# Two attention layers followed by a top-two mixture of experts

A Trainium2 kernel in Tile, and a series of changes to it. Each change is traced through the code, then its result is given.

For each batch, `layer0` runs multi-head attention by head pairs, with score and value matmuls in PSUM, maxima on the vector engine and Exp on the scalar engine, and adds the input, which `residual` turns into token rows by 32 by 32 transposes. `attend` runs a second attention over layer-normed rows. For the first B-1 batches, `dispatch` scatters normed rows into the DRAM tile `group.rows`; in the last batch `experts` walks that tile in blocks of 256 rows, fetching packed weights from `wpack` by indirect DMA and storing results to `group.y`, while `dense` applies all experts to the last batch. `Results` gathers the expert rows, adds them to the saved sums, and `store` transposes each total back to channels. Semaphores are generated from the recorded accesses to tiles, and `tc.issue_after` adds issue order on one engine.

## The inputs

The reference program's inputs, by name, type and shape:

~~~text
x: float32 [8, 256, 32, 32]
L0_conv_w_qkv: float32 [256, 1536]
L0_conv_b_qkv: float32 [1536]
L0_conv_w_out: float32 [512, 256]
L0_conv_b_out: float32 [256]
L1_attn_W: float32 [256, 256]
L1_ffn_router_w: float32 [8, 256]
L1_ffn_w1: float32 [8, 256, 256]
L1_ffn_b1: float32 [8, 256]
L1_ffn_w2: float32 [8, 256, 256]
L1_ffn_b2: float32 [8, 256]
~~~

## The kernel

This version passes the check below. Parts that the changes do not touch are left out, as marked.

~~~python
from contextlib import ExitStack, nullcontext
import concourse.bass as bass
import concourse.tile as tile
from concourse import mybir
from concourse.bass import ts
from concourse.masks import make_identity
from concourse._compat import with_exitstack
from concourse.ap import dram_disjoint_views
F32 = mybir.dt.float32
I32 = mybir.dt.int32
AF = mybir.ActivationFunctionType
ALU = mybir.AluOpType
AX = mybir.AxisListType
BEHIND = mybir.DependencyInfo(mybir.DependencyClass.Sync, mybir.DependencyReason.DATA)
@with_exitstack
def kernel_body(
    ctx: ExitStack,
    tc: tile.TileContext,
    x: bass.AP,
    w_qkv: bass.AP,
    b_qkv: bass.AP,
    w_out: bass.AP,
# ... lines 23 to 30 left out
):
    nc = tc.nc
    P = 128
    B, C, S = x.shape
    E, D, FF = w1.shape
    INNER = w_out.shape[0]
    DK = 64
    SCALE = DK ** (-0.5)
    NCC = C // P
    NT = S // P
    NH2 = S // 512
    NPAIR = INNER // P
    NFC = FF // P
    GROUPS = [list(range(B - 1))]
    R = 2
    BR = R * P
    WROW = NCC * FF + NFC * D + NFC + D
    NWB = 3
    NXB = NWB + 1
    SQ = 32
    NQ = P // SQ
    DQ = D // NQ
    RUN = BR // SQ
    dram = ctx.enter_context(tc.tile_pool(name="dram", bufs=1, space=bass.MemoryType.DRAM))
    const = ctx.enter_context(tc.tile_pool(name="const", bufs=1))
    one = ctx.enter_context(tc.tile_pool(name="one", bufs=1))
    two = ctx.enter_context(tc.tile_pool(name="two", bufs=2))
    four = ctx.enter_context(tc.tile_pool(name="four", bufs=4))
    expp = ctx.enter_context(tc.tile_pool(name="expp", bufs=6))
    small = ctx.enter_context(tc.tile_pool(name="small", bufs=6))
    rowp = ctx.enter_context(tc.tile_pool(name="rowp", bufs=3))
    keep = ctx.enter_context(tc.tile_pool(name="keep", bufs=8))
    ps_big = ctx.enter_context(tc.tile_pool(name="ps_big", bufs=3, space=bass.MemoryType.PSUM))
    ps_acc = ctx.enter_context(tc.tile_pool(name="ps_acc", bufs=2, space=bass.MemoryType.PSUM))
    def big(name):
        return ps_big.tile([P, 1024], F32, tag="big", name=name)
    def acc(name):
        return ps_acc.tile([P, 512], F32, tag="acc", name=name)
    scrap = const.tile([P, 512], F32, name="scrap")
# ... lines 70 to 73 left out
    def load_x(b):
        xT = two.tile([P, NCC, S], F32, tag="xT", name=f"xT_{b}")
        nc.sync.dma_start(xT, x[b].rearrange("(cc p) s -> p cc s", p=P))
        return xT
    wqkv = const.tile([P, NCC, 3, INNER], F32, name="wqkv")
    w_raw = one.tile([P, NCC, 3 * INNER], F32, tag="res", name="w_raw")
    next_x = two.tile([P, NCC, S], F32, tag="xT", name="xT_0")
# ... lines 81 to 91 left out
    b_rows = two.tile([NPAIR, 2, P], F32, tag="xb", name="b_rows")
# ... lines 93 to 97 left out
    b_v = const.tile([P, INNER], F32, name="b_v")
# ... lines 99 to 101 left out
    wo = const.tile([P, NPAIR, C], F32, name="wo")
    nc.sync.dma_start(wo, w_out.rearrange("(g p) c -> p g c", p=P))
    b_o = const.tile([P, C], F32, name="b_o")
    nc.sync.dma_start(b_o, b_out.partition_broadcast(P))
    W_rows = two.tile([P, NCC, D], F32, tag="tr", name="W_rows")
    nc.gpsimd.dma_start(W_rows, W.rearrange("(ec p) d -> p ec d", p=P))
    r_rows = two.tile([E, D], F32, tag="hb", name="r_rows")
    nc.gpsimd.dma_start(r_rows, router_w)
    b1_rows = four.tile([E * NFC, P], F32, tag="vs", name="b1_rows")
    nc.gpsimd.dma_start(b1_rows, b1.rearrange("e (fc p) -> (e fc) p", p=P))
    ident = const.tile([P, P], F32, name="ident")
    make_identity(nc, ident)
    rank = const.tile([P, NT, E], F32, name="rank")
    for e in range(E):
        nc.gpsimd.memset(rank[:, :, e : e + 1], float(E - e))
    e_iota = const.tile([P, E], F32, name="e_iota")
    nc.gpsimd.iota(
        e_iota, [[1, E]], base=0, channel_multiplier=0, allow_small_or_imprecise_dtypes=True
    )
    NBMAX = max(2 * len(g) * S // BR + E - 1 for g in GROUPS)
    b_iota = const.tile([P, NBMAX], F32, name="b_iota")
    nc.gpsimd.iota(
        b_iota, [[1, NBMAX]], base=0, channel_multiplier=0, allow_small_or_imprecise_dtypes=True
    )
    p_iota = const.tile([P, 1], F32, name="p_iota")
    nc.gpsimd.iota(
        p_iota, [[1, 1]], base=0, channel_multiplier=1, allow_small_or_imprecise_dtypes=True
    )
    ones = const.tile([P, P], F32, name="ones")
    nc.gpsimd.memset(ones, 1.0)
    before = const.tile([P, P], F32, name="before")
    nc.gpsimd.affine_select(
        before,
        ones,
        pattern=[[1, P]],
        base=0,
        channel_multiplier=-1,
        compare_op=ALU.is_gt,
        fill=0.0,
    )
    later = const.tile([P, E, NT], F32, name="later")
    nc.gpsimd.memset(later, 1.0)
    nc.gpsimd.memset(later[:, :, 0:1], 0.0)
    wpack = dram.tile([E * P, WROW], F32, name="wpack")
    wbs = [const.tile([P, WROW], F32, name=f"wb_{i}") for i in range(NWB)]
# ... lines 147 to 149 left out
    b_qk = const.tile([P, 2, NPAIR], F32, name="b_qk")
    nc.vector.tensor_copy(b_qk.rearrange("p t g -> p (t g)"), ps[:, : 2 * NPAIR])
    b_qks = const.tile([P, 2, NPAIR], F32, name="b_qks")
# ... lines 153 to 160 left out
    WT = const.tile([P, NCC, D], F32, name="WT")
    nc.vector.tensor_copy(WT.rearrange("p dc e -> p (dc e)"), ps)
    ps = acc("ps_r")
    for dc in range(NCC):
        nc.tensor.transpose(ps[:, ts(dc, E)], r_rows[:, ts(dc, P)], ident[:E, :E])
    NG, GC = 4, P // 4
    rT = const.tile([P, NCC, GC], F32, name="rT")
    nc.vector.memset(rT, 0.0)
    nc.vector.tensor_copy(rT[:, :, :E], ps[:, : NCC * E].rearrange("p (dc e) -> p dc e", e=E))
    ps = acc("ps_b1")
    nc.tensor.transpose(ps[:, : E * NFC], b1_rows, ident[: E * NFC, : E * NFC])
    b1T = const.tile([P, E * NFC], F32, name="b1T")
    nc.vector.tensor_copy(b1T, ps[:, : E * NFC])
    NB = NT // NH2
    def bcast(t, n):
        return t.unsqueeze(2).to_broadcast([P, NT, n])
    class Norm:
        def __init__(self, t, dst, eps, name):
            self.t, self.dst, self.eps, self.name = t, dst, eps, name
            self.mv = small.tile([P, NT, 2], F32, tag="mv", name=f"mv_{name}")
            self.rstd = small.tile([P, NT], F32, tag="rstd", name=f"rstd_{name}")
        def blocks(self, first, end):
            t, mv, rstd = self.t, self.mv, self.rstd
            for i in range(first, end):
                st = small.tile(
# ... lines 186 to 188 left out
                nc.vector.bn_aggr(mv[:, i, :], st)
            some = rstd[:, first:end]
            nc.vector.tensor_scalar_add(some, mv[:, first:end, 1], self.eps)
            nc.scalar.activation(some, some, AF.Sqrt)
# ... lines 193 to 203 left out
    def layer_norm(t, dst, eps, name):
        return Norm(t, dst, eps, name).blocks(0, NT)
    def to_channels(t, dst, name):
        for cc in range(NCC):
            pt = big(f"pt_{name}_{cc}")
            for i in range(NT):
                nc.tensor.transpose(pt[:, ts(i, P)], t[:, i, ts(cc, P)], ident)
            copied = nc.vector.tensor_copy(dst[:, cc, :], pt)
        return copied
    def prepare():
# ... lines 214 to 216 left out
        def fill(group):
            per = E * group.cap // (2 * P)
            return [
                nc.sync.dma_start(
                    group.rows.rearrange("(p c r) d -> p c (r d)", p=P, r=2)[:, c : c + 32],
                    zero.unsqueeze(1).to_broadcast([P, 32, 2 * D]),
                )
                for c in range(0, per, 32)
            ]
        first = fill(groups[0])[0]
        with tc.issue_after(first.ins):
            pack()
    def pack():
        wp = wpack.rearrange("(e p) c -> e p c", p=P)
        src = w1.rearrange("e (k cc c) f -> k cc e c f", k=NQ, c=SQ)
        for k in range(NQ):
            for cc in range(NCC):
                nc.sync.dma_start(wp[:, ts(k, SQ), ts(cc, FF)], src[k, cc])
        at = NCC * FF
        for fc in range(NFC):
            nc.sync.dma_start(
                wp[:, :, at + fc * D : at + (fc + 1) * D],
                w2.rearrange("e (fc p) d -> fc e p d", p=P)[fc],
            )
        at += NFC * D
        nc.sync.dma_start(
            wpack.rearrange("(e p) c -> p e c", p=P)[:, :, at : at + NFC],
            b1T.rearrange("p (e fc) -> p e fc", fc=NFC),
        )
        at += NFC
        for e in range(E):
            nc.sync.dma_start(wp[e, :, at : at + D], b2[e].partition_broadcast(P))
    evicted = {}
    def evict(dst, pq, g, t, scalar):
        scale = SCALE if t == 0 else 1.0
        if scalar:
            return nc.scalar.activation(
                dst, pq, AF.Identity, bias=b_qks[:, t, g : g + 1], scale=scale
            )
        return nc.vector.tensor_scalar(
            dst, pq, b_qk[:, t, g : g + 1], scale, ALU.add, ALU.mult
        )
    def project(b, xT, g, t, scalar=False):
        pq = big(f"pqk_{b}_{g}_{t}")
        dst = two.tile([P, S], F32, tag=f"qk{t}", name=f"qk{t}_{b}_{g}")
# ... lines 262 to 274 left out
    def project_pair(b, xT, g):
        pq = big(f"pqk_{b}_{g}")
        dsts, left = [], []
        for t in range(2):
            dst = two.tile([P, S], F32, tag=f"qk{t}", name=f"qk{t}_{b}_{g}")
# ... lines 280 to 294 left out
    class Begin:
        def __init__(self, b, xT):
            self.b, self.xT = b, xT
            self.v = None
            self.qks = [[]]
            self.todo = list(range(NT))
        def values(self, n, single=False):
            b = self.b
            if self.v is None:
                self.v = one.tile([P, NT, INNER], F32, tag="v", name=f"v_{b}")
# ... lines 305 to 321 left out
        def project(self, scalar):
            t = len(self.qks[0])
            self.qks[0].append(project(self.b, self.xT, 0, t, scalar))
        def at(self, place):
            if place == "norm 1" or place == "norm 2":
                self.project(True)
            self.values(1)
        def all(self):
            for _ in range(3):
                self.values(2)
            for _ in range(2):
                self.project(False)
        def rest(self):
            assert len(self.todo) == 2
            self.values(2, single=True)
    def nothing(*_):
        pass
    def load_squares(b):
        xs = one.tile([P, C // SQ, NH2, P], F32, tag="xa", name=f"xs_{b}")
        src = x[b].rearrange("(g c) (n a k) -> a n c g k", c=SQ, n=NH2, a=NQ)
        for a in range(NQ):
            for n in range(NH2):
                nc.sync.dma_start(xs[ts(a, SQ), :, n, :], src[a, n])
        return xs
    def residual(b, xs):
        t1 = one.tile([P, NT, C], F32, tag="t1", name=f"t1_{b}")
        for n in range(NH2):
            nc.vector.transpose(
                t1[:, ts(n, NB), :].rearrange("p i (g c) -> p i g c", c=SQ),
                xs[:, :, n, :].rearrange("p g (i t) -> p i g t", i=NB),
            )
        nc.gpsimd.tensor_add(t1, t1, b_o.unsqueeze(1).to_broadcast([P, NT, C]))
        return t1
    def layer0(b, xT, begun, routing, xs):
        v, qks = begun.v, begun.qks
        array = None
        res = one.tile([P, NPAIR, S], F32, tag="res", name=f"res_{b}")
        steps = [(g, j) for g in range(NPAIR) for j in range(NT)]
        LAG = 2
        PROJECT = [(0, 3), *((g, 1) for g in range(1, NPAIR - 1))]
        seconds, turned = {}, {}
        relay = nc.gpsimd if b == 0 else nc.sync
        pss, firsts, nmaxes, exps, sums, vss = {}, {}, {}, {}, {}, {}
        po, copied, counted = None, None, None
        def score(at, h, n):
            g, j = steps[at]
# ... lines 368 to 381 left out
        def first_max(at, h):
            g, j = steps[at]
            nmax = small.tile([P, 1], F32, tag="nmax1", name=f"nmax1_{b}_{g}_{j}_{h}")
            firsts[at, h] = nc.vector.tensor_reduce(
                nmax, pss[at, h][:, ts(0, 512)], AX.X, ALU.max, negate=True
            )
            nmaxes[at, h] = nmax
        def second_max(at, h):
            g, j = steps[at]
            nmax = small.tile([P, 1], F32, tag="nmax", name=f"nmax_{b}_{g}_{j}_{h}")
# ... lines 392 to 401 left out
        def soften(at, h):
            g, j = steps[at]
            if h == 0:
                sums[at] = small.tile([P, 2], F32, tag="sums", name=f"sums_{b}_{g}_{j}")
            ex = expp.tile([P, 1024], F32, tag="exps", name=f"ex_{b}_{g}_{j}_{h}")
# ... lines 407 to 415 left out
        def divide(at):
            g, j = steps[at]
            rs = small.tile([P, 2], F32, tag="rs", name=f"rs_{b}_{g}_{j}")
            nc.vector.reciprocal(rs, sums.pop(at))
            vs = four.tile([P, 2, DK], F32, tag="vs", name=f"vs_{b}_{g}_{j}")
            divided = nc.vector.tensor_mul(
                vs,
                v[:, j, ts(g, P)].rearrange("p (h d) -> p h d", d=DK),
                rs.unsqueeze(2).to_broadcast([P, 2, DK]),
            )
            vss[at] = vs
            return divided
        def gather_values(at, turn):
# ... lines 429 to 433 left out
            for half in range(2):
                keys = ts(half, DK)
                n = (half + turn) % 2
                for h in range(2):
# ... lines 438 to 444 left out
                    if h == 0 and (j > 0 or turn > 0):
                        tc.add_manual_dep(mm.ins, past[1 - half].ins.name, BEHIND)
                turned[half] = relay.nop()
                tc.add_manual_dep(turned[half].ins, mm.ins.name, BEHIND)
            if turn == 0:
                return mm
            vss.pop(at)
            for h in range(2):
                exps.pop((at, h))
            if j == NT - 1:
                copied = [
                    nc.scalar.copy(
                        res[:, g, ts(n, 512)].rearrange("c (i a t) -> c i a t", i=NB, a=NQ),
                        po[n].rearrange("c (a i t) -> c i a t", i=NB, a=NQ),
                    )
                    for n in range(NH2)
                ]
            return mm
        last = len(steps) - 1
        def share(behind=None):
            try:
                return routing.send(behind)
            except StopIteration:
                return None
        for at in range(last + LAG + 1):
            g, j = steps[min(at, last)]
            early = at > LAG and j == 1 and (g, j) not in PROJECT
            if at <= last:
                with tc.issue_after(counted.ins) if counted else nullcontext():
                    score(at, 0, 0)
            if 0 < at <= last + 1:
                with tc.issue_after(counted.ins) if counted else nullcontext():
                    score(at - 1, 1, 1)
                second_max(at - 1, 1)
                soften(at - 1, 1)
            if at >= LAG:
                with tc.issue_after(counted.ins) if counted else nullcontext():
                    gather_values(at - LAG, 0)
                counted = None
            if at <= last:
                with tc.issue_after(seconds[1].ins) if 1 in seconds else nullcontext():
                    first_max(at, 0)
                score(at, 0, 1)
                score(at, 1, 0)
                second_max(at, 0)
                if not early:
                    soften(at, 0)
                with tc.issue_after(seconds[0].ins):
                    ahead = divide(at - 1) if at > 0 else seconds[0]
                with tc.issue_after(ahead.ins):
                    first_max(at, 1)
            elif at == last + 1:
                evicted["divided"] = divide(last)
            if at == 0:
                begun.rest()
                share()
            if at >= LAG:
                array = gather_values(at - LAG, 1)
            if early:
                with tc.issue_after(copied[0].ins), tc.issue_after(copied[1].ins):
                    soften(at, 0)
            if at <= last and (g, j) in PROJECT:
                with tc.issue_after(firsts[at, 1].ins), tc.issue_after(array.ins):
                    share(firsts[at, 1])
                    pair, pq, mm = project_pair(b, xT, g + 1)
                qks.append(pair)
                if (g, j) == PROJECT[-1]:
                    with tc.issue_after(firsts[at, 1].ins):
                        t1 = residual(b, xs)
                if g == 0:
                    with tc.issue_after(mm.ins), tc.issue_after(firsts[at, 1].ins):
                        counted = share(pq)
                if b == B - 1 and (g, j) == PROJECT[-1]:
                    with tc.issue_after(firsts[at, 1].ins):
                        plan(groups[0])
            elif at <= last and (g, j) > PROJECT[1]:
                share(firsts[at, 1])
        for _ in routing:
            pass
        for i in range(NT):
            pr = acc(f"pr_{b}_{i}")
            for g in range(NPAIR):
                nc.tensor.matmul(
                    pr[:, :C], res[:, g, ts(i, P)], wo[:, g, :], start=(g == 0), stop=(g == NPAIR - 1)
                )
            nc.vector.tensor_add(t1[:, i, :], pr[:, :C], t1[:, i, :])
        return t1
    def attend(b, t1, fill, tick=nothing):
        n1 = one.tile([P, NT, D], F32, tag="n", name=f"n1_{b}")
        layer_norm(t1, n1, 1e-5, f"a{b}")
        fill("norm 1")
        nT = one.tile([P, NCC, S], F32, tag="nT", name=f"nT_{b}")
        to_channels(n1, nT, f"n1_{b}")
        fill("normed 1")
        xa = one.tile([P, NCC, S], F32, tag="xa", name=f"xa_{b}")
        for ec in range(NCC):
            px = big(f"px_{b}_{ec}")
            for dc in range(NCC):
                for n in range(NH2):
                    nc.tensor.matmul(
# ... lines 545 to 552 left out
        def scores(i):
# ... lines 554 to 563 left out
            nmax = small.tile([P, 1], F32, tag="nmax", name=f"nmax_{b}_{i}")
            tick(("max", i), nc.vector.tensor_reduce(nmax, psc, AX.X, ALU.max, negate=True))
            ex = expp.tile([P, 1024], F32, tag="exps", name=f"ex1_{b}_{i}")
            ssum = small.tile([P, 1], F32, tag="ssum", name=f"ssum_{b}_{i}")
            nc.scalar.activation(ex, psc, AF.Exp, bias=nmax, scale=1.0, accum_out=ssum)
            return ex, ssum
        def turn(i, ex):
            sq = expp.tile([P, S], F32, tag="exps", name=f"sq_{b}_{i}")
            nc.vector.transpose(sq, ex)
            aT = expp.tile([P, S], F32, tag="exps", name=f"aT_{b}_{i}")
            to = aT.rearrange("p (m a q) -> p a m q", a=NQ, q=SQ)
            since = sq.rearrange("p (m k q) -> p k m q", k=NQ, q=SQ)
            for a in range(NQ):
                for k in range(NQ):
                    move = nc.sync.dma_start if (a + k) % 2 else nc.scalar.copy
                    move(to[ts(k, SQ), a], since[ts(a, SQ), k])
            return [aT[:, ts(m, P)] for m in range(NT)]
        def turn_now(i, ex):
            pt = big(f"pa_{b}_{i}")
            for m in range(NT):
                nc.tensor.transpose(pt[:, ts(m, P)], ex[:, ts(m, P)], ident)
            aT = two.tile([P, S], F32, tag="tr", name=f"aT_{b}_{i}")
            nc.vector.tensor_copy(aT, pt)
            return [aT[:, ts(m, P)] for m in range(NT)]
        def mix(i, aT, ssum):
# ... lines 589 to 594 left out
            rs = small.tile([P, 1], F32, tag="rs1", name=f"rs1_{b}_{i}")
# ... lines 596 to 618 left out
    def logits(b, nT):
# ... lines 620 to 630 left out
        lT = two.tile([P, n], F32, tag="hb", name=f"lT_{b}")
        nc.scalar.copy(lT, pl[:, :n])
        return lT
    def gates(b, lT):
        def tmp(tag):
            return small.tile([P, NT, E], F32, tag=tag, name=f"{tag}_{b}", bufs=1)
        def col(tag):
            return small.tile([P, NT], F32, tag=tag, name=f"{tag}_{b}", bufs=1)
# ... lines 639 to 656 left out
        nc.vector.tensor_mul(p, p, bcast(z, E))
        def first_of_max(src, tag):
            top, best = col(f"{tag}_top"), col(f"{tag}_best")
            hot = tmp(f"{tag}_hot")
            nc.vector.tensor_reduce(top, src, AX.X, ALU.max)
            nc.vector.tensor_tensor(hot, src, bcast(top, E), ALU.is_equal)
            nc.vector.tensor_mul(hot, hot, rank)
            nc.vector.tensor_reduce(best, hot, AX.X, ALU.max)
            nc.vector.tensor_tensor(hot, hot, bcast(best, E), ALU.is_equal)
            return top, hot
# ... lines 667 to 674 left out
        gate = keep.tile([P, 2, NT], F32, tag="gate", name=f"gate_{b}")
# ... lines 676 to 678 left out
    class Group:
        def __init__(self, n, items):
            self.n, self.items = n, items
            self.cap = len(items) * S
            self.nb = 2 * self.cap // BR + E - 1
            self.rows = dram.tile([E * self.cap, D], F32, name=f"rows_{n}")
            self.views = dram_disjoint_views(self.rows, 2 * NT * len(items))
            self.y = dram.tile([self.nb * BR, D], F32, name=f"y_{n}")
            self.sums = [dram.tile([P, NT, D], F32, name=f"sums_{b}") for b in items]
            self.counts = None
            self.kept = {}
    groups = [Group(n, items) for n, items in enumerate(GROUPS)]
    def normed(b, t2, fill, tick=nothing, norm=None):
        if norm is None:
            n2 = one.tile([P, NT, D], F32, tag="n", name=f"n2_{b}")
# ... lines 694 to 698 left out
        nT = one.tile([P, NCC, S], F32, tag="nT", name=f"n2T_{b}")
# ... lines 700 to 704 left out
    def dispatch(b, n2, l, group):
        gate, hots = yield from gates(b, l)
        def tmp(tag):
            return small.tile([P, NT, E], F32, tag=tag, name=f"{tag}_{b}", bufs=1)
# ... lines 709 to 718 left out
        cn = small.tile([P, 2, NT, E], F32, tag="d_cn", name=f"d_cn_{b}", bufs=1)
        nc.vector.tensor_copy(cn.rearrange("p t i e -> p (t i e)"), pcn[:, : 2 * NT * E])
        yield counted
        per = small.tile([P, E, NT], F32, tag="d_per", name=f"d_per_{b}", bufs=1)
        nc.vector.tensor_copy(per, cn[:, 1].rearrange("p i e -> p e i"))
        upto = small.tile([P, E, NT], F32, tag="d_upto", name=f"d_upto_{b}", bufs=1)
# ... lines 725 to 735 left out
        counts = keep.tile([P, E], F32, tag="counts", name=f"counts_{b}")
# ... lines 737 to 746 left out
        for k in range(2):
# ... lines 748 to 750 left out
            row = keep.tile([P, NT], F32, tag=f"row{k}", name=f"row{k}_{b}")
            nc.vector.tensor_reduce(row, sel, AX.X, ALU.add)
            nc.vector.tensor_mul(sel, hot, e_iota.unsqueeze(1).to_broadcast([P, NT, E]))
            exp = keep.tile([P, NT], F32, tag=f"exp{k}", name=f"exp{k}_{b}")
            nc.vector.tensor_reduce(exp, sel, AX.X, ALU.add)
            to = small.tile([P, NT], F32, tag="d_to", name=f"d_to_{b}_{k}", bufs=2)
            nc.vector.scalar_tensor_tensor(to, exp, float(group.cap), row, ALU.mult, ALU.add)
            kept.append((row, exp))
            at = small.tile([P, NT], I32, tag=f"d_at{k}", name=f"d_at{k}_{b}", bufs=1)
# ... lines 760 to 762 left out
        for k in range(2):
            for i in range(NT):
# ... lines 765 to 772 left out
                if behind is not None:
                    tc.add_manual_dep(scatter.ins, behind.ins.name, BEHIND)
    def plan(group):
# ... lines 776 to 778 left out
        def tmp(tag, shape, dtype=F32):
            return small.tile([P, *shape], dtype, tag=tag, name=f"{tag}_{n}", bufs=1)
# ... lines 781 to 793 left out
        first = keep.tile([P, E], F32, tag="first", name=f"first_{n}", bufs=2)
        nc.vector.tensor_sub(first, ends, blocks)
        mine = tmp("p_mine", [nb, E])
        of = b_iota[:, :nb].unsqueeze(2).to_broadcast([P, nb, E])
        nc.vector.tensor_tensor(
            mine, of, ends.unsqueeze(1).to_broadcast([P, nb, E]), ALU.is_ge
        )
        e_of = tmp("p_e", [nb])
        nc.vector.tensor_reduce(e_of, mine, AX.X, ALU.add)
        nc.vector.tensor_scalar_min(e_of, e_of, float(E - 1))
        nc.vector.tensor_tensor(
            mine,
            e_of.unsqueeze(2).to_broadcast([P, nb, E]),
            e_iota.unsqueeze(1).to_broadcast([P, nb, E]),
            ALU.is_equal,
        )
        base = tmp("p_base", [E])
        nc.vector.tensor_scalar_mul(base, first, -float(BR))
        work = tmp("p_work", [nb, E])
        lo, hi = tmp("p_lo", [nb]), tmp("p_hi", [nb])
        nc.vector.tensor_mul(work, mine, base.unsqueeze(1).to_broadcast([P, nb, E]))
        nc.vector.tensor_reduce(lo, work, AX.X, ALU.add)
        nc.vector.scalar_tensor_tensor(lo, b_iota[:, :nb], float(BR), lo, ALU.mult, ALU.add)
        nc.vector.tensor_scalar_min(lo, lo, float(cap - BR))
        nc.vector.scalar_tensor_tensor(lo, e_of, float(cap), lo, ALU.mult, ALU.add)
        row_at = keep.tile([P, NBMAX], I32, tag="row_at", name=f"row_at_{n}", bufs=2)
        nc.vector.tensor_copy(row_at[:, :nb], lo)
        nc.vector.tensor_scalar(hi, e_of, float(P), p_iota, ALU.mult, ALU.add)
        same = tmp("p_same", [nb])
        nc.vector.tensor_tensor(
            same[:, NXB:], e_of[:, NXB:], e_of[:, : nb - NXB], ALU.is_equal
        )
        nc.vector.scalar_tensor_tensor(
            hi[:, NXB:], same[:, NXB:], float(E * P), hi[:, NXB:], ALU.mult, ALU.add
        )
        w_at = keep.tile([P, NBMAX], I32, tag="w_at", name=f"w_at_{n}", bufs=2)
        nc.vector.tensor_copy(w_at[:, :nb], hi)
        group.first = first
        group.where = row_at, w_at
    def places(group):
        first = group.first
        for b in group.items:
            gate, kept = group.kept[b]
            ats = []
            for k, (row, exp) in enumerate(kept):
                hot = small.tile([P, NT, E], F32, tag="d_sel", name=f"p_hot_{b}_{k}", bufs=1)
                nc.vector.tensor_tensor(
                    hot,
                    exp.unsqueeze(2).to_broadcast([P, NT, E]),
                    e_iota.unsqueeze(1).to_broadcast([P, NT, E]),
                    ALU.is_equal,
                )
                nc.vector.tensor_mul(
                    hot, hot, first.unsqueeze(1).to_broadcast([P, NT, E])
                )
                to = small.tile([P, NT], F32, tag="d_to", name=f"p_to_{b}_{k}", bufs=2)
                nc.vector.tensor_reduce(to, hot, AX.X, ALU.add)
                nc.vector.scalar_tensor_tensor(to, to, float(BR), row, ALU.mult, ALU.add)
                at = keep.tile([P, NT], I32, tag=f"yat{k}", name=f"yat{k}_{b}")
                nc.vector.tensor_copy(at, to)
                ats.append(at)
            group.kept[b] = gate, ats
    def experts(group, behind):
        n = group.n
        row_at, w_at = group.where
        loads = []
        wbs_x = [*wbs, one.tile([P, WROW], F32, tag="v", name="wb_x")]
        def fetch(b):
            wb = wbs_x[b % NXB]
            nc.gpsimd.indirect_dma_start(
                out=wb[:, :],
                out_offset=None,
                in_=wpack[:, :],
                in_offset=bass.IndirectOffsetOnAxis(ap=w_at[:, b : b + 1], axis=0),
                bounds_check=E * P - 1,
                oob_is_err=False,
            )
            xr = rowp.tile([P, RUN, DQ], F32, tag="xr", name=f"xr_{n}_{b}")
            with tc.issue_after(loads[-1].ins) if loads else nullcontext():
                at = nc.sync.value_load(
                    row_at[0:1, b : b + 1], min_val=0, max_val=E * group.cap - BR
                )
            mine = group.rows[bass.ds(at, BR), :].rearrange("(s t) (k d) -> k t s d", s=RUN, k=NQ)
            for k in range(NQ):
                loads.append(nc.sync.dma_start(xr[ts(k, SQ)], mine[k]))
            return xr
        def turned(b, xr):
            xb = two.tile([P, NCC, BR], F32, tag="xb", name=f"xb_{n}_{b}")
            with tc.issue_after(behind.ins):
                nc.vector.transpose(
                    xb.rearrange("p cc (s t) -> p s cc t", t=SQ),
                    xr.rearrange("p s (cc c) -> p s cc c", c=SQ),
                )
            return xb
        def hidden(b, xb):
            wb = wbs_x[b % NXB]
            ph = big(f"ph_{n}_{b}")
            for fc in range(NFC):
                for dc in range(NCC):
                    nc.tensor.matmul(
                        ph[:, ts(fc, BR)],
                        wb[:, dc * FF + fc * P : dc * FF + (fc + 1) * P],
                        xb[:, dc, :],
                        start=(dc == 0),
                        stop=(dc == NCC - 1),
                    )
            hT = two.tile([P, NFC, BR], F32, tag=f"qk{b % 2}", name=f"hb_{n}_{b}")
            at = NCC * FF + NFC * D
            for fc in range(NFC):
                nc.scalar.activation(
                    hT[:, fc, :],
                    ph[:, ts(fc, BR)],
                    AF.Gelu,
                    bias=wb[:, at + fc : at + fc + 1],
                    scale=1.0,
                )
            return hT
        def collect(b, hT):
            wb = wbs_x[b % NXB]
            py = acc(f"pe_{n}_{b}")
            at = NCC * FF
            for r in range(R):
                for fc in range(NFC):
                    nc.tensor.matmul(
                        py[:, ts(r, D)],
                        hT[:, fc, ts(r, P)],
                        wb[:, at + fc * D : at + (fc + 1) * D],
                        start=(fc == 0),
                        stop=(fc == NFC - 1),
                    )
            at += NFC * D + NFC
            yb = two.tile([P, R, D], F32, tag="yb", name=f"yb_{n}_{b}")
            added = nc.vector.tensor_add(
                yb,
                py.rearrange("p (r d) -> p r d", d=D),
                wb[:, at : at + D].unsqueeze(1).to_broadcast([P, R, D]),
            )
            nc.sync.dma_start(group.y[ts(b, BR), :].rearrange("(r p) d -> p r d", r=R), yb)
            if b == NXB:
                with tc.issue_after(added.ins):
                    places(group)
        rows, hiddens = {}, {}
        for b in range(group.nb + 3):
            if b - 2 in rows:
                hiddens[b - 2] = hidden(b - 2, rows.pop(b - 2))
            if b < group.nb:
                rows[b] = fetch(b)
            if b - 1 in rows:
                rows[b - 1] = turned(b - 1, rows.pop(b - 1))
            if b - 3 in hiddens:
                collect(b - 3, hiddens.pop(b - 3))
    class Results:
        SLOTS = 8
        PLACES = {
# ... lines 948 to 950 left out
            ("mixed", 0): (4, 2, 0),
            **{("mixed", i): (3, 2, 1 if i > 2 else 0) for i in range(1, 7)},
            "gates": (3, 3, 0),
            ("dense", 0): (1, 3, 2),
# ... lines 955 to 961 left out
        def __init__(self, group):
            self.group = group
            self.units = [(b, i) for b in group.items for i in range(NT)]
            self.yks = [
                two.tile([P, self.SLOTS // 2, 2, D], F32, tag="xT", name=f"yk_{n}")
                for n in range(2)
            ]
            self.sent, self.added = 0, 0
            self.pairs, self.totals = [], []
            self.whole = []
        def slot(self, at):
            return self.yks[at // (self.SLOTS // 2) % 2][:, at % (self.SLOTS // 2)]
        def load(self, n):
            b = self.group.items[n]
            if n % 2 == 0:
                self.pair = one.tile(
                    [P, 2, NT, D], F32, tag=("v", "res")[n // 2 % 2], name=f"o_{b}"
                )
            self.totals.append(self.pair[:, n % 2])
            nc.sync.dma_start(self.totals[n], self.group.sums[n])
        def gather(self, behind=None):
# ... lines 983 to 988 left out
            for k in range(2):
# ... lines 990 to 997 left out
                if behind is not None:
                    tc.add_manual_dep(ins.ins, behind.ins.name, BEHIND)
        def add(self):
            at = self.added
            if at == len(self.units):
# ... lines 1003 to 1022 left out
        def begin(self):
            self.load(0)
            for _ in range(2):
                self.gather()
        def tick(self, place, behind=None):
            added, sent, stored = self.PLACES.get(place, (0, 0, 0))
            if added:
                with tc.issue_after(behind.ins):
                    for _ in range(added):
                        self.add()
            for _ in range(sent):
                self.gather(behind)
            for _ in range(stored):
                if self.whole:
                    b, total, n = self.whole.pop(0)
                    store(b, total, n)
    def store(b, total, n):
        oT = two.tile([P, D // SQ, P], F32, tag="qk1", name=f"oT_{b}_{n}")
        nc.vector.transpose(
            oT.rearrange("p g (i t) -> p i g t", i=NB),
            total[:, ts(n, NB), :].rearrange("p i (g c) -> p i g c", c=SQ),
        )
        dst = out[b].rearrange("(g c) (n a k) -> n a c g k", c=SQ, n=NH2, a=NQ)
        for a in range(NQ):
            queue = nc.scalar if b == B - 1 and a % 2 else nc.sync
            queue.dma_start(dst[n, a], oT[ts(a, SQ)])
    def dense(b, t2, norm, tick):
        def weights(e):
            wb = wbs[e % NWB]
            nc.sync.dma_start(
                wb[:, : NCC * FF].rearrange("p (dc f) -> p dc f", f=FF),
                w1[e].rearrange("(dc p) f -> p dc f", p=P),
            )
            nc.sync.dma_start(
                wb[:, NCC * FF : NCC * FF + NFC * D].rearrange("p (fc d) -> p fc d", d=D),
                w2[e].rearrange("(fc p) d -> p fc d", p=P),
            )
        b2_rows = two.tile([E, D], F32, tag="xb", name="b2_rows")
# ... lines 1061 to 1071 left out
        all_gates = small.tile([P, NT, E], F32, tag="d_both", name=f"all_gates_{b}", bufs=1)
        second = small.tile([P, NT, E], F32, tag="d_rows", name=f"second_{b}", bufs=1)
# ... lines 1074 to 1076 left out
        def biases():
# ... lines 1078 to 1080 left out
            gT = two.tile([E, S], F32, tag="tr", name=f"gT_{b}")
# ... lines 1082 to 1091 left out
        def hidden(e, n):
            wb = wbs[e % NWB]
            ph = big(f"pdh_{e}_{n}")
            for fc in range(NFC):
                for dc in range(NCC):
                    nc.tensor.matmul(
                        ph[:, ts(fc, 512)],
                        wb[:, dc * FF + fc * P : dc * FF + (fc + 1) * P],
                        nT[:, dc, ts(n, 512)],
                        start=(dc == 0),
                        stop=(dc == NCC - 1),
                    )
            hT = two.tile([P, NFC, 512], F32, tag="qk0", name=f"dh_{e}_{n}")
            for fc in range(NFC):
                nc.scalar.activation(
                    hT[:, fc, :],
                    ph[:, ts(fc, 512)],
                    AF.Gelu,
                    bias=b1T[:, e * NFC + fc : e * NFC + fc + 1],
                    scale=1.0,
                )
            return hT
        def collect(e, n, hT):
            wb = wbs[e % NWB]
            for i in range(0, NT // NH2, 2):
                py = acc(f"pdy_{e}_{n}_{i}")
                for j in range(2):
                    for fc in range(NFC):
                        nc.tensor.matmul(
                            py[:, ts(j, D)],
                            hT[:, fc, ts(i + j, P)],
                            wb[:, NCC * FF + fc * D : NCC * FF + (fc + 1) * D],
                            start=(fc == 0),
                            stop=(fc == NFC - 1),
                        )
                for j in range(2):
                    block = n * (NT // NH2) + i + j
                    added = nc.vector.scalar_tensor_tensor(
                        t2[:, block, :],
                        py[:, ts(j, D)],
                        all_gates[:, block, e : e + 1],
                        t2[:, block, :],
                        ALU.mult,
                        ALU.add,
                    )
            tick(("dense", e * NH2 + n), added)
            if n == NH2 - 1 and e + NWB < E:
                weights(e + NWB)
            if e == E - 1:
                store(b, t2, n)
# ... lines 1142 to 1155 left out
    for b in range(B):
# ... lines 1157 to 1159 left out
        if b > 0:
            xs = load_squares(b)
        t1 = layer0(b, xT, begun, routing, xs)
        if b + 1 < B:
            begun = Begin(b + 1, next_x)
            t2 = attend(b, t1, begun.at)
            n2, _, l = normed(b, t2, begun.at)
            nc.sync.dma_start(groups[0].sums[b], t2)
            routing = dispatch(b, n2, l, groups[0])
            continue
        experts(groups[0], evicted["divided"])
        others = Results(groups[0])
        others.begin()
        norm = None
        def fill(place):
            nonlocal norm
            others.tick(place)
            if place == "last products":
                norm = Norm(t1, one.tile([P, NT, D], F32, tag="xa", name=f"n2_{b}"), 1e-5, f"f{b}")
                return norm.blocks(0, NT - 1)
        t2 = attend(b, t1, fill, others.tick)
        dense(b, t2, norm, others.tick)
        assert others.added == len(others.units) and not others.whole
_INS = [
    "x",
# ... lines 1185 to 1195 left out
def kernel(**inputs):
# ... lines 1197 to 1203 left out
    for name in _INS:
# ... lines 1205 to 1208 left out
        args.append(
            nc.dram_tensor(
# ... lines 1211 to 1213 left out
    args.append(nc.dram_tensor("out_0_dram", flat, F32, kind="ExternalOutput").ap())
# ... lines 1215 to 1219 left out
~~~

## The check

Each version is built for the chip and then run in the instruction-level simulator with its race detector on. The run must end, and the outputs must be finite and agree with the reference within bounds. A version can fail by a data race (a PSUM bank conflict among them), a semaphore race, a deadlock, NaN or inf, wrong values, a read of memory that it has not written, or a refusal by the build. The simulator fills memory that was never written with NaN and refuses most reads of bytes that still belong to an earlier tile. Tile gives a tile its slot at its first write; tiles of one tag take their slots in the order in which the code first writes them, while other ready work may be reordered; a deadlock over slots is found when the kernel is built.

## Change 1, to the kernel above

~~~diff
--- before.py
+++ after.py
@@ -873,11 +873,9 @@
                 at = nc.sync.value_load(
                     row_at[0:1, b : b + 1], min_val=0, max_val=E * group.cap - BR
                 )
-            mine = group.rows[bass.ds(at, BR), :].rearrange("(s t) (k d) -> k t s d", s=RUN, k=NQ)
+            mine = group.rows[bass.ds(at, BR), :].rearrange("(t s) (k d) -> k t s d", s=RUN, k=NQ)
             for k in range(NQ):
                 loads.append(nc.sync.dma_start(xr[ts(k, SQ)], mine[k]))
-            return xr
-        def turned(b, xr):
             xb = two.tile([P, NCC, BR], F32, tag="xb", name=f"xb_{n}_{b}")
             with tc.issue_after(behind.ins):
                 nc.vector.transpose(
@@ -928,20 +926,20 @@
                 py.rearrange("p (r d) -> p r d", d=D),
                 wb[:, at : at + D].unsqueeze(1).to_broadcast([P, R, D]),
             )
-            nc.sync.dma_start(group.y[ts(b, BR), :].rearrange("(r p) d -> p r d", r=R), yb)
+            rows_of = group.y[ts(b, BR), :].rearrange("(t r s) d -> s t r d", r=R, s=NQ)
+            for s in range(NQ):
+                nc.sync.dma_start(rows_of[s], yb[ts(s, SQ)])
             if b == NXB:
                 with tc.issue_after(added.ins):
                     places(group)
         rows, hiddens = {}, {}
-        for b in range(group.nb + 3):
-            if b - 2 in rows:
-                hiddens[b - 2] = hidden(b - 2, rows.pop(b - 2))
+        for b in range(group.nb + 2):
+            if b - 1 in rows:
+                hiddens[b - 1] = hidden(b - 1, rows.pop(b - 1))
             if b < group.nb:
                 rows[b] = fetch(b)
-            if b - 1 in rows:
-                rows[b - 1] = turned(b - 1, rows.pop(b - 1))
-            if b - 3 in hiddens:
-                collect(b - 3, hiddens.pop(b - 3))
+            if b - 2 in hiddens:
+                collect(b - 2, hiddens.pop(b - 2))
     class Results:
         SLOTS = 8
         PLACES = {
~~~

The change loads each expert block with row t*RUN+s at partition t, run s, performs the transpose inside `fetch`, stores `yb` through four DMAs, and shortens the loop in `experts` by one stage. Two things are to be checked: whether the `rows_of` view returns every `yb` row to its own row of `group.y`, and whether `xb` and `wbs_x` slots are reused only after their last readers.

`RUN` is 256/32 = 8, so `mine[k]` puts row 8t+s of the block at partition 32k+t, run s. The Trainium skill, page "VectorE: DVE Perf Modes", describes the vector transpose as independent 32x32 blocks, so `xb` column 32s+t holds row 8t+s. `collect` uses `hT[:, fc, ts(r, P)]`, so `yb` partition p, half r comes from column 128r+p: run 4r+p//32, t = p%32, hence row 8t+4r+p//32. In `rows_of[s]`, element (t, r) is row 8t+4r+s, fed from `yb[ts(s, SQ)]`, whose p//32 is s. The four stores cover 4*32*2 = 256 rows, each once and each its own.

`xb` has two slots. Block b writes one in trip b, `hidden` reads it at the start of trip b+1, and block b+2 takes it in trip b+2. `wbs_x[b % NXB]` is rewritten by `fetch(b+4)`, in trip b+4, and its last reader, `collect(b)`, stands in trip b+2. Every reader precedes the next writer in the code, so the generated waits protect both.

Verdict: it passes the check.

Result: the version passed the check.

## Change 2, to the kernel above

~~~diff
--- before.py
+++ after.py
@@ -172,6 +172,8 @@
     b1T = const.tile([P, E * NFC], F32, name="b1T")
     nc.vector.tensor_copy(b1T, ps[:, : E * NFC])
     NB = NT // NH2
+    SQ = 32
+    NQ = P // SQ
     def bcast(t, n):
         return t.unsqueeze(2).to_broadcast([P, NT, n])
     class Norm:
@@ -228,10 +230,10 @@
             pack()
     def pack():
         wp = wpack.rearrange("(e p) c -> e p c", p=P)
-        src = w1.rearrange("e (k cc c) f -> k cc e c f", k=NQ, c=SQ)
-        for k in range(NQ):
-            for cc in range(NCC):
-                nc.sync.dma_start(wp[:, ts(k, SQ), ts(cc, FF)], src[k, cc])
+        for dc in range(NCC):
+            nc.sync.dma_start(
+                wp[:, :, ts(dc, FF)], w1.rearrange("e (dc p) f -> dc e p f", p=P)[dc]
+            )
         at = NCC * FF
         for fc in range(NFC):
             nc.sync.dma_start(
@@ -852,7 +854,9 @@
                 at = keep.tile([P, NT], I32, tag=f"yat{k}", name=f"yat{k}_{b}")
                 nc.vector.tensor_copy(at, to)
                 ats.append(at)
-            group.kept[b] = gate, ats
+                if k > 0:
+                    group.kept[b] = gate, ats
+                yield
     def experts(group, behind):
         n = group.n
         row_at, w_at = group.where
@@ -880,17 +884,17 @@
         def turned(b, xr):
             xb = two.tile([P, NCC, BR], F32, tag="xb", name=f"xb_{n}_{b}")
             with tc.issue_after(behind.ins):
-                nc.vector.transpose(
+                squares = nc.vector.transpose(
                     xb.rearrange("p cc (s t) -> p s cc t", t=SQ),
                     xr.rearrange("p s (cc c) -> p s cc c", c=SQ),
                 )
-            return xb
+            return xb, squares
         def hidden(b, xb):
             wb = wbs_x[b % NXB]
             ph = big(f"ph_{n}_{b}")
             for fc in range(NFC):
                 for dc in range(NCC):
-                    nc.tensor.matmul(
+                    last = nc.tensor.matmul(
                         ph[:, ts(fc, BR)],
                         wb[:, dc * FF + fc * P : dc * FF + (fc + 1) * P],
                         xb[:, dc, :],
@@ -907,41 +911,46 @@
                     bias=wb[:, at + fc : at + fc + 1],
                     scale=1.0,
                 )
-            return hT
-        def collect(b, hT):
+            return hT, last
+        def collect(b, hT, last, squares):
             wb = wbs_x[b % NXB]
             py = acc(f"pe_{n}_{b}")
             at = NCC * FF
-            for r in range(R):
-                for fc in range(NFC):
-                    nc.tensor.matmul(
-                        py[:, ts(r, D)],
-                        hT[:, fc, ts(r, P)],
-                        wb[:, at + fc * D : at + (fc + 1) * D],
-                        start=(fc == 0),
-                        stop=(fc == NFC - 1),
-                    )
+            with tc.issue_after(last.ins):
+                for r in range(R):
+                    for fc in range(NFC):
+                        nc.tensor.matmul(
+                            py[:, ts(r, D)],
+                            hT[:, fc, ts(r, P)],
+                            wb[:, at + fc * D : at + (fc + 1) * D],
+                            start=(fc == 0),
+                            stop=(fc == NFC - 1),
+                        )
             at += NFC * D + NFC
             yb = two.tile([P, R, D], F32, tag="yb", name=f"yb_{n}_{b}")
-            added = nc.vector.tensor_add(
-                yb,
-                py.rearrange("p (r d) -> p r d", d=D),
-                wb[:, at : at + D].unsqueeze(1).to_broadcast([P, R, D]),
-            )
-            nc.sync.dma_start(group.y[ts(b, BR), :].rearrange("(r p) d -> p r d", r=R), yb)
-            if b == NXB:
+            with tc.issue_after(squares.ins):
+                added = nc.vector.tensor_add(
+                    yb,
+                    py.rearrange("p (r d) -> p r d", d=D),
+                    wb[:, at : at + D].unsqueeze(1).to_broadcast([P, R, D]),
+                )
+            nc.scalar.dma_start(group.y[ts(b, BR), :].rearrange("(r p) d -> p r d", r=R), yb)
+            if b >= NXB:
                 with tc.issue_after(added.ins):
-                    places(group)
+                    next(placed, None)
         rows, hiddens = {}, {}
+        placed = places(group)
+        assert group.nb - NXB >= 2 * len(group.items)
+        last = squares = None
         for b in range(group.nb + 3):
             if b - 2 in rows:
-                hiddens[b - 2] = hidden(b - 2, rows.pop(b - 2))
+                hiddens[b - 2], last = hidden(b - 2, rows.pop(b - 2))
             if b < group.nb:
                 rows[b] = fetch(b)
             if b - 1 in rows:
-                rows[b - 1] = turned(b - 1, rows.pop(b - 1))
+                rows[b - 1], squares = turned(b - 1, rows.pop(b - 1))
             if b - 3 in hiddens:
-                collect(b - 3, hiddens.pop(b - 3))
+                collect(b - 3, hiddens.pop(b - 3), last, squares)
     class Results:
         SLOTS = 8
         PLACES = {
~~~

The change packs `w1` into `wpack` by 128-channel chunks, makes `places` a generator advanced from `collect`, orders `collect` behind other blocks' instructions, and stores `yb` from the scalar queue. Two things are to be checked: whether `places` finishes every batch of the group before `Results` reads `group.kept`, and whether each partition and chunk of `wpack` holds the channel that `xb` holds there.

`places` yields after each of two `k` per batch and sets `group.kept[b]` before the second yield, so 2(B-1) calls finish it. `collect` calls `next(placed, None)` for every block from `NXB` = 4 on, which is `nb` - 4 calls. With S = 1024, `nb` is 8(B-1)+E-1, and the assertion requires enough. `Results(groups[0])` is built after `experts` returns, so this place holds.

`DQ` is 256/4 = 64. Partition group k of `xr` takes channels 64k to 64k+63, and `turned` cuts them by 32, so `xb` partition 32k+c, chunk cc holds channel 64k+32cc+c. The new `pack` puts channel 128dc+32k+c at that partition and chunk. Both agree only where k = 3cc, which is (k, cc) = (0, 0) and (3, 1). Partition 32, chunk 0 multiplies token channel 64 by `w1` row 32.

The matmuls in `hidden` therefore pair six of the eight 32-channel pieces with wrong weight rows. All addresses are legal and all bytes written, so `group.y` carries finite but wrong expert outputs into the results.

Verdict: it gives wrong values.

Result: the version gave wrong values.

~~~text
output 0 (8, 256, 32, 32): relative error 2.172e-01 (under 2e-2 is asked for); farthest at (5, 227, 8, 20): 4.615520000457764 for 1.132176399230957
~~~

## Change 3, on top of change 1

~~~diff
--- before.py
+++ after.py
@@ -47,10 +47,6 @@
     WROW = NCC * FF + NFC * D + NFC + D
     NWB = 3
     NXB = NWB + 1
-    SQ = 32
-    NQ = P // SQ
-    DQ = D // NQ
-    RUN = BR // SQ
     dram = ctx.enter_context(tc.tile_pool(name="dram", bufs=1, space=bass.MemoryType.DRAM))
     const = ctx.enter_context(tc.tile_pool(name="const", bufs=1))
     one = ctx.enter_context(tc.tile_pool(name="one", bufs=1))
@@ -127,6 +123,10 @@
     nc.gpsimd.iota(
         p_iota, [[1, 1]], base=0, channel_multiplier=1, allow_small_or_imprecise_dtypes=True
     )
+    r_iota = const.tile([P, 1], F32, name="r_iota")
+    nc.gpsimd.iota(
+        r_iota, [[1, 1]], base=0, channel_multiplier=R, allow_small_or_imprecise_dtypes=True
+    )
     ones = const.tile([P, P], F32, name="ones")
     nc.gpsimd.memset(ones, 1.0)
     before = const.tile([P, P], F32, name="before")
@@ -172,6 +172,8 @@
     b1T = const.tile([P, E * NFC], F32, name="b1T")
     nc.vector.tensor_copy(b1T, ps[:, : E * NFC])
     NB = NT // NH2
+    SQ = 32
+    NQ = P // SQ
     def bcast(t, n):
         return t.unsqueeze(2).to_broadcast([P, NT, n])
     class Norm:
@@ -228,10 +230,10 @@
             pack()
     def pack():
         wp = wpack.rearrange("(e p) c -> e p c", p=P)
-        src = w1.rearrange("e (k cc c) f -> k cc e c f", k=NQ, c=SQ)
-        for k in range(NQ):
-            for cc in range(NCC):
-                nc.sync.dma_start(wp[:, ts(k, SQ), ts(cc, FF)], src[k, cc])
+        for dc in range(NCC):
+            nc.sync.dma_start(
+                wp[:, :, ts(dc, FF)], w1.rearrange("e (dc p) f -> dc e p f", p=P)[dc]
+            )
         at = NCC * FF
         for fc in range(NFC):
             nc.sync.dma_start(
@@ -494,7 +496,7 @@
                 with tc.issue_after(ahead.ins):
                     first_max(at, 1)
             elif at == last + 1:
-                evicted["divided"] = divide(last)
+                divide(last)
             if at == 0:
                 begun.rest()
                 share()
@@ -808,13 +810,13 @@
             ALU.is_equal,
         )
         base = tmp("p_base", [E])
-        nc.vector.tensor_scalar_mul(base, first, -float(BR))
+        nc.vector.tensor_scalar(base, first, -float(BR), r_iota, ALU.mult, ALU.add)
         work = tmp("p_work", [nb, E])
         lo, hi = tmp("p_lo", [nb]), tmp("p_hi", [nb])
         nc.vector.tensor_mul(work, mine, base.unsqueeze(1).to_broadcast([P, nb, E]))
         nc.vector.tensor_reduce(lo, work, AX.X, ALU.add)
         nc.vector.scalar_tensor_tensor(lo, b_iota[:, :nb], float(BR), lo, ALU.mult, ALU.add)
-        nc.vector.tensor_scalar_min(lo, lo, float(cap - BR))
+        nc.vector.tensor_scalar_min(lo, lo, float(cap - R))
         nc.vector.scalar_tensor_tensor(lo, e_of, float(cap), lo, ALU.mult, ALU.add)
         row_at = keep.tile([P, NBMAX], I32, tag="row_at", name=f"row_at_{n}", bufs=2)
         nc.vector.tensor_copy(row_at[:, :nb], lo)
@@ -853,10 +855,9 @@
                 nc.vector.tensor_copy(at, to)
                 ats.append(at)
             group.kept[b] = gate, ats
-    def experts(group, behind):
+    def experts(group):
         n = group.n
         row_at, w_at = group.where
-        loads = []
         wbs_x = [*wbs, one.tile([P, WROW], F32, tag="v", name="wb_x")]
         def fetch(b):
             wb = wbs_x[b % NXB]
@@ -868,20 +869,19 @@
                 bounds_check=E * P - 1,
                 oob_is_err=False,
             )
-            xr = rowp.tile([P, RUN, DQ], F32, tag="xr", name=f"xr_{n}_{b}")
-            with tc.issue_after(loads[-1].ins) if loads else nullcontext():
-                at = nc.sync.value_load(
-                    row_at[0:1, b : b + 1], min_val=0, max_val=E * group.cap - BR
-                )
-            mine = group.rows[bass.ds(at, BR), :].rearrange("(t s) (k d) -> k t s d", s=RUN, k=NQ)
-            for k in range(NQ):
-                loads.append(nc.sync.dma_start(xr[ts(k, SQ)], mine[k]))
+            xr = rowp.tile([P, R, D], F32, tag="xr", name=f"xr_{n}_{b}")
+            nc.gpsimd.indirect_dma_start(
+                out=xr.rearrange("p r d -> p (r d)"),
+                out_offset=None,
+                in_=group.rows[:, :],
+                in_offset=bass.IndirectOffsetOnAxis(ap=row_at[:, b : b + 1], axis=0),
+            )
+            px = big(f"px_{n}_{b}")
+            for dc in range(NCC):
+                for r in range(R):
+                    nc.tensor.transpose(px[:, ts(dc * R + r, P)], xr[:, r, ts(dc, P)], ident)
             xb = two.tile([P, NCC, BR], F32, tag="xb", name=f"xb_{n}_{b}")
-            with tc.issue_after(behind.ins):
-                nc.vector.transpose(
-                    xb.rearrange("p cc (s t) -> p s cc t", t=SQ),
-                    xr.rearrange("p s (cc c) -> p s cc c", c=SQ),
-                )
+            nc.vector.tensor_copy(xb.rearrange("p c t -> p (c t)"), px[:, : NCC * BR])
             return xb
         def hidden(b, xb):
             wb = wbs_x[b % NXB]
@@ -926,9 +926,7 @@
                 py.rearrange("p (r d) -> p r d", d=D),
                 wb[:, at : at + D].unsqueeze(1).to_broadcast([P, R, D]),
             )
-            rows_of = group.y[ts(b, BR), :].rearrange("(t r s) d -> s t r d", r=R, s=NQ)
-            for s in range(NQ):
-                nc.sync.dma_start(rows_of[s], yb[ts(s, SQ)])
+            nc.sync.dma_start(group.y[ts(b, BR), :].rearrange("(p r) d -> p r d", r=R), yb)
             if b == NXB:
                 with tc.issue_after(added.ins):
                     places(group)
@@ -1165,7 +1163,7 @@
             nc.sync.dma_start(groups[0].sums[b], t2)
             routing = dispatch(b, n2, l, groups[0])
             continue
-        experts(groups[0], evicted["divided"])
+        experts(groups[0])
         others = Results(groups[0])
         others.begin()
         norm = None
~~~

The change gathers expert rows by indirect DMA, R consecutive rows per partition, transposes them on the tensor engine, and repacks `w1` by 128-channel chunks. Two things are to be checked: whether `row_at`, `px` and the store to `group.y` agree on which row each partition and r hold, and whether `xb` and `wpack` agree on the channel at each partition and chunk.

`base` is now -256*first plus `r_iota`, which is 2p. The one-hot `mine` selects one expert, so `row_at[p, b]` becomes e*cap + 256(b-first) + 2p. A block inside the expert reaches at most cap-2, which the clamp at `cap - R` leaves alone. The index counts rows of D = 256 and each partition of `xr` takes R*D = 512 values, so `xr[p, r]` is block row 2p+r. The transposes write it to `px` column (2dc+r)*128+p, and the flat copy makes that `xb[:, dc, 128r+p]`. `collect` reads column 128r+p into `yb[p, r]`, and the store's "(p r) d -> p r d" sends it to row 2p+r. All three agree.

Transposing `xr[:, r, ts(dc, P)]` puts channel 128dc+c on partition c, chunk dc of `xb`. `pack` reads `w1` as "e (dc p) f", so `wpack` partition c, columns `ts(dc, FF)` hold weight row 128dc+c. Both operands of each matmul in `hidden` carry the same channel on each partition.

Verdict: it passes the check.

Result: the version passed the check.

## Change 4, to the kernel above

~~~diff
--- before.py
+++ after.py
@@ -852,7 +852,9 @@
                 at = keep.tile([P, NT], I32, tag=f"yat{k}", name=f"yat{k}_{b}")
                 nc.vector.tensor_copy(at, to)
                 ats.append(at)
-            group.kept[b] = gate, ats
+                if k > 0:
+                    group.kept[b] = gate, ats
+                yield
     def experts(group, behind):
         n = group.n
         row_at, w_at = group.where
@@ -880,17 +882,17 @@
         def turned(b, xr):
             xb = two.tile([P, NCC, BR], F32, tag="xb", name=f"xb_{n}_{b}")
             with tc.issue_after(behind.ins):
-                nc.vector.transpose(
+                squares = nc.vector.transpose(
                     xb.rearrange("p cc (s t) -> p s cc t", t=SQ),
                     xr.rearrange("p s (cc c) -> p s cc c", c=SQ),
                 )
-            return xb
+            return xb, squares
         def hidden(b, xb):
             wb = wbs_x[b % NXB]
             ph = big(f"ph_{n}_{b}")
             for fc in range(NFC):
                 for dc in range(NCC):
-                    nc.tensor.matmul(
+                    last = nc.tensor.matmul(
                         ph[:, ts(fc, BR)],
                         wb[:, dc * FF + fc * P : dc * FF + (fc + 1) * P],
                         xb[:, dc, :],
@@ -907,41 +909,46 @@
                     bias=wb[:, at + fc : at + fc + 1],
                     scale=1.0,
                 )
-            return hT
-        def collect(b, hT):
+            return hT, last
+        def collect(b, hT, last, squares):
             wb = wbs_x[b % NXB]
             py = acc(f"pe_{n}_{b}")
             at = NCC * FF
-            for r in range(R):
-                for fc in range(NFC):
-                    nc.tensor.matmul(
-                        py[:, ts(r, D)],
-                        hT[:, fc, ts(r, P)],
-                        wb[:, at + fc * D : at + (fc + 1) * D],
-                        start=(fc == 0),
-                        stop=(fc == NFC - 1),
-                    )
+            with tc.issue_after(last.ins):
+                for r in range(R):
+                    for fc in range(NFC):
+                        nc.tensor.matmul(
+                            py[:, ts(r, D)],
+                            hT[:, fc, ts(r, P)],
+                            wb[:, at + fc * D : at + (fc + 1) * D],
+                            start=(fc == 0),
+                            stop=(fc == NFC - 1),
+                        )
             at += NFC * D + NFC
             yb = two.tile([P, R, D], F32, tag="yb", name=f"yb_{n}_{b}")
-            added = nc.vector.tensor_add(
-                yb,
-                py.rearrange("p (r d) -> p r d", d=D),
-                wb[:, at : at + D].unsqueeze(1).to_broadcast([P, R, D]),
-            )
-            nc.sync.dma_start(group.y[ts(b, BR), :].rearrange("(r p) d -> p r d", r=R), yb)
-            if b == NXB:
+            with tc.issue_after(squares.ins):
+                added = nc.vector.tensor_add(
+                    yb,
+                    py.rearrange("p (r d) -> p r d", d=D),
+                    wb[:, at : at + D].unsqueeze(1).to_broadcast([P, R, D]),
+                )
+            nc.scalar.dma_start(group.y[ts(b, BR), :].rearrange("(r p) d -> p r d", r=R), yb)
+            if b >= NXB:
                 with tc.issue_after(added.ins):
-                    places(group)
+                    next(placed, None)
         rows, hiddens = {}, {}
+        placed = places(group)
+        assert group.nb - NXB >= 2 * len(group.items)
+        last = squares = None
         for b in range(group.nb + 3):
             if b - 2 in rows:
-                hiddens[b - 2] = hidden(b - 2, rows.pop(b - 2))
+                hiddens[b - 2], last = hidden(b - 2, rows.pop(b - 2))
             if b < group.nb:
                 rows[b] = fetch(b)
             if b - 1 in rows:
-                rows[b - 1] = turned(b - 1, rows.pop(b - 1))
+                rows[b - 1], squares = turned(b - 1, rows.pop(b - 1))
             if b - 3 in hiddens:
-                collect(b - 3, hiddens.pop(b - 3))
+                collect(b - 3, hiddens.pop(b - 3), last, squares)
     class Results:
         SLOTS = 8
         PLACES = {
~~~

The change makes `places` a generator advanced from `collect`, orders the matmuls and addition of `collect` behind other blocks' instructions, and stores `yb` from the scalar queue. Two things are to be checked: whether `places` sets `group.kept` for every batch before `Results` reads it, and whether the edges from `last` and `squares` form no cycle with the slot waits on `xb`, `yb` and PSUM tiles.

`places` yields twice per batch and sets `group.kept[b]` at k = 1 before yielding, so all batches are set after 2(B-1) calls. `collect` advances it once for each block b >= 4, giving `nb` - 4 calls. `nb` is 2(B-1)*1024/256 + E - 1 = 8(B-1)+E-1, so the calls exceed 2(B-1), and the assertion checks this. `Results(groups[0])` is constructed after `experts` returns, when every batch is in place.

In trip b, `last` comes from `hidden(b-2)` and `squares` from `turned(b-1)`, both written above `collect(b-3)`. The transpose for b-1 needs the `xb` slot of b-3, freed by `hidden(b-3)` in trip b-1. `hidden(b-2)` needs the `big` slot of b-5, the `qk` slot of b-6 and the weights that follow `collect(b-6)`. `collect(b-3)` needs the `acc` and `yb` slots of b-5, released by that block's addition and store. Each needed instruction stands earlier in the code, and so do both new edges' sources; all edges point backwards and no cycle can close.

Verdict: it passes the check.

Result: the version passed the check.

## Change 5, on top of change 3

~~~diff
--- before.py
+++ after.py
@@ -174,6 +174,8 @@
     NB = NT // NH2
     SQ = 32
     NQ = P // SQ
+    def own(t, i):
+        return t.rearrange("c (n p i) -> c n i p", n=NH2, i=NB)[:, i // NB, i % NB, :]
     def bcast(t, n):
         return t.unsqueeze(2).to_broadcast([P, NT, n])
     class Norm:
@@ -1035,7 +1037,7 @@
     def store(b, total, n):
         oT = two.tile([P, D // SQ, P], F32, tag="qk1", name=f"oT_{b}_{n}")
         nc.vector.transpose(
-            oT.rearrange("p g (i t) -> p i g t", i=NB),
+            oT.rearrange("p g (t i) -> p i g t", i=NB),
             total[:, ts(n, NB), :].rearrange("p i (g c) -> p i g c", c=SQ),
         )
         dst = out[b].rearrange("(g c) (n a k) -> n a c g k", c=SQ, n=NH2, a=NQ)
~~~

The change defines a helper `own` and makes `store` write the transposed values of block i at columns t*NB+i of `oT`. Two things are to be checked: whether the token that `residual` and `res` place at each partition and block of `total` is the one `store` writes out, and whether `nc.vector.transpose` fills every element of `oT` through the strided output view.

`load_squares` puts column n*512+128a+k of `x` in partition group a of `xs`, column k. `residual` reads k as "(i t)", so `t1` partition 32a+t, block 4n+i is token n*512+128a+32i+t. The copy into `res` turns "(a i t)" into "(i a t)", so `pr` has the same token in that row and block. `store` sends column k of partition group a of `oT` to output column n*512+128a+k. Its view is now "p g (t i)", which puts that row at k = 4t+i instead of 32i+t. These are equal only if 31i = 3t, which is (i, t) = (0, 0) and (3, 31). Partition 0 of block 1 holds token 32 and is written to column 1.

For t below 32 and i below 4, the columns 4t+i run over 0 to 127 once each, so every element of `oT` is written and the values stay finite. The defect is purely the order: in every 128-column segment, 126 columns of the output receive another token's values.

Verdict: it gives wrong values.

Result: the version gave wrong values.

~~~text
output 0 (8, 256, 32, 32): relative error 1.397e+00 (under 2e-2 is asked for); farthest at (4, 23, 27, 20): -7.4269118309021 for 9.273144721984863
~~~

## Change 6, on top of change 3

~~~diff
--- before.py
+++ after.py
@@ -174,6 +174,8 @@
     NB = NT // NH2
     SQ = 32
     NQ = P // SQ
+    def own(t, i):
+        return t.rearrange("c (n p i) -> c n i p", n=NH2, i=NB)[:, i // NB, i % NB, :]
     def bcast(t, n):
         return t.unsqueeze(2).to_broadcast([P, NT, n])
     class Norm:
@@ -350,7 +352,7 @@
         for n in range(NH2):
             nc.vector.transpose(
                 t1[:, ts(n, NB), :].rearrange("p i (g c) -> p i g c", c=SQ),
-                xs[:, :, n, :].rearrange("p g (i t) -> p i g t", i=NB),
+                xs[:, :, n, :].rearrange("p g (t i) -> p i g t", i=NB),
             )
         nc.gpsimd.tensor_add(t1, t1, b_o.unsqueeze(1).to_broadcast([P, NT, C]))
         return t1
@@ -454,13 +456,7 @@
             for h in range(2):
                 exps.pop((at, h))
             if j == NT - 1:
-                copied = [
-                    nc.scalar.copy(
-                        res[:, g, ts(n, 512)].rearrange("c (i a t) -> c i a t", i=NB, a=NQ),
-                        po[n].rearrange("c (a i t) -> c i a t", i=NB, a=NQ),
-                    )
-                    for n in range(NH2)
-                ]
+                copied = [nc.scalar.copy(res[:, g, ts(n, 512)], po[n]) for n in range(NH2)]
             return mm
         last = len(steps) - 1
         def share(behind=None):
@@ -527,7 +523,7 @@
             pr = acc(f"pr_{b}_{i}")
             for g in range(NPAIR):
                 nc.tensor.matmul(
-                    pr[:, :C], res[:, g, ts(i, P)], wo[:, g, :], start=(g == 0), stop=(g == NPAIR - 1)
+                    pr[:, :C], own(res[:, g, :], i), wo[:, g, :], start=(g == 0), stop=(g == NPAIR - 1)
                 )
             nc.vector.tensor_add(t1[:, i, :], pr[:, :C], t1[:, i, :])
         return t1
@@ -1035,7 +1031,7 @@
     def store(b, total, n):
         oT = two.tile([P, D // SQ, P], F32, tag="qk1", name=f"oT_{b}_{n}")
         nc.vector.transpose(
-            oT.rearrange("p g (i t) -> p i g t", i=NB),
+            oT.rearrange("p g (t i) -> p i g t", i=NB),
             total[:, ts(n, NB), :].rearrange("p i (g c) -> p i g c", c=SQ),
         )
         dst = out[b].rearrange("(g c) (n a k) -> n a c g k", c=SQ, n=NH2, a=NQ)
~~~

The change makes `residual` and `store` use the (t i) token order, copies `po` into `res` unpermuted, and reads `res` through `own` for the output projection. Two things are to be checked: whether `own`, `residual` and `store` assign the same token to each partition and block, and whether `nc.vector.transpose` handles the strided views of `xs` and `oT` as 32 by 32 blocks.

`xs` holds column n*512+128a+k of `x` in partition group a. Reading k as "(t i)" gives `t1` partition p = 32a+t, block 4n+i the token n*512+128a+4t+i, which is n*512+4p+i. The plain copy leaves token n*512+k of `po[n]` at `res` column n*512+k. `own` splits columns as "(n p i)" with n = 2 and i = 4, so p runs over 128 and block 4n+i selects columns n*512+4p+i. `pr` row p thus has the token of `t1` row p. In `store`, that row lands in `oT` column 4t+i of group a and leaves for output column n*512+128a+4t+i, again n*512+4p+i. All three agree.

The last dimension of each transpose view has 32 elements: t with step 4 in `xs` and `oT`, c with step 1 on the other side. For fixed i and g, each 32-partition group forms one 32x32 block, the unit the Trainium skill gives for this engine in "VectorE: DVE Perf Modes". The columns 4t+i cover 0 to 127 once.

Verdict: it passes the check.

Result: the version passed the check.

## Change 7, on top of change 3

~~~diff
--- before.py
+++ after.py
@@ -350,7 +350,7 @@
         for n in range(NH2):
             nc.vector.transpose(
                 t1[:, ts(n, NB), :].rearrange("p i (g c) -> p i g c", c=SQ),
-                xs[:, :, n, :].rearrange("p g (i t) -> p i g t", i=NB),
+                xs[:, :, n, :].rearrange("p g (t i) -> p i g t", i=NB),
             )
         nc.gpsimd.tensor_add(t1, t1, b_o.unsqueeze(1).to_broadcast([P, NT, C]))
         return t1
~~~

The change makes `residual` read `xs` in the (t i) order, so that block i of `t1` takes every NB-th column. Two things are to be checked: whether each row of `t1` holds the same token as the row of `pr` added to it, and whether `store` writes each row to the output column of the token that `residual` placed there.

`load_squares` leaves column n*512+128a+k of `x` in partition group a of `xs`. With k read as "(t i)", `t1` partition 32a+t, block 4n+i now holds token n*512+128a+4t+i. The copy into `res` still reads `po[n]` as "(a i t)" and writes "(i a t)", so `res[:, g, ts(4n+i, P)]` has token n*512+128a+32i+t at column 32a+t, and `pr` has it in that row. `nc.vector.tensor_add(t1[:, i, :], pr[:, :C], t1[:, i, :])` adds the two. They are the same token only if 31i = 3t, in two of the 128 rows that one a and n give. Partition 0 of block 1 adds token 32's attention to token 1's input.

`store` views `oT` as "p g (i t)", so that row goes to output column n*512+128a+32i+t. This is the column of the attention token, not of the one `residual` placed there. The input term is therefore permuted against everything else: every sum outside those two rows mixes two tokens, and the finite output is wrong.

Verdict: it gives wrong values.

Result: the version gave wrong values.

~~~text
output 0 (8, 256, 32, 32): relative error 1.395e+00 (under 2e-2 is asked for); farthest at (4, 174, 4, 7): 9.972753524780273 for -7.942468643188477
~~~
